# A change to a kernel

A Trainium2 kernel in raw Bass. Each change is traced through the code before it is run; then its result is given, and at the end why.

## The inputs

The reference program's inputs, by name, type and shape:

~~~text
L0_attn_x: float32 [2, 512, 256]
L0_attn_qkv_w: float32 [3072, 256]
L0_attn_qkv_b: float32 [3072]
L0_attn_out_w: float32 [256, 2048]
L0_attn_out_b: float32 [256]
L0_attn_sinks: float32 [32]
L0_ffn_ln1_w: float32 [256]
L0_ffn_wq: float32 [256, 2048]
L0_ffn_wk: float32 [256, 512]
L0_ffn_wv: float32 [256, 512]
L0_ffn_wo: float32 [2048, 256]
L0_ffn_ln2_w: float32 [256]
L0_ffn_gate_w: float32 [256, 8]
L0_ffn_w1: float32 [8, 256, 1024]
L0_ffn_w2: float32 [8, 1024, 256]
L0_ffn_w3: float32 [8, 256, 1024]
L0_c: float32 [2, 256]
L0_wmod: float32 [256, 1536]
~~~

## The kernel

This version passes the check below. Parts that the changes do not touch are left out, as marked.

~~~python
from contextlib import ExitStack
import concourse.bass as bass
from concourse import mybir
F32 = mybir.dt.float32
F32R = mybir.dt.float32r
U32 = mybir.dt.uint32
I32 = mybir.dt.int32
ALU = mybir.AluOpType
ACT = mybir.ActivationFunctionType
P = 128
BATCH, SEQ, D = 2, 512, 256
NT = BATCH * SEQ // P
TB = SEQ // P
KC = D // P
HD = 64
HALF = HD // 2
NKV, QM = 8, 4
HQ = QM * HD
QKV = HQ + 2 * HD
NE, FF = 8, 1024
# ... lines 21 to 35 left out
QUAD = 4 * TB
NQUAD = NU // QUAD
# ... lines 38 to 47 left out
def ahead(u):
    quad, m = divmod(u, QUAD)
# ... lines 50 to 75 left out
def count_items():
# ... lines 77 to 80 left out
    high = 0
    for p, item in enumerate(every):
        ITEM[item] = p + 1
        high += by_scalar(item)
        HIGH[item] = high
# ... lines 86 to 93 left out
def build(nc, x, w_attn, wo_attn, b_attn, outb, sinks, w_ffn, wo_ffn, ln1, ln2, gate, w_moe,
# ... lines 95 to 98 left out
    with ctx:
# ... lines 100 to 104 left out
        def sem(name):
            return ctx.enter_context(nc.semaphore(name))
# ... lines 107 to 132 left out
        graw = sb("graw", [P, KC, NE])
        junk = sb("junk", [P, 1])
        gw = sb("gw", [P, KC, 2 * NE], F32R)
        pick = sb_att("pick", [P, P], F32R)
        biasv = sb_att("biasv", [P, NKV * HD], F32R)
# ... lines 138 to 170 left out
        biasraw = oS[0:33, :, :].rearrange("p c n -> p (c n)")
# ... lines 172 to 203 left out
        slotr = sb("slotr", [P, 2 * NT])
        slots = sb("slots", [P, 2 * NT], U32)
# ... lines 206 to 220 left out
        earlier = tab[:, TP:TP + (NT + 1) * NT].rearrange("p (t s) -> p t s", s=NT)
# ... lines 222 to 258 left out
        ld_t = sem("ld_t")
        ld_i = sem("ld_i")
        ld_wq = sem("ld_wq")
        ld_wkv = sem("ld_wkv")
        ld_wo = sem("ld_wo")
        ld_q = sem("ld_q")
        ld_kt = sem("ld_kt")
        st_out = sem("st_out_of_stage")
        st_k = sem("st_k0")
        ld_e = [sem(f"ld_e{q}") for q in range(NPC)]
        ld_xg = sem("ld_xg")
        ld_g = [[sem(f"ld_g{i}_{t}") for t in range(NT)] for i in range(2)]
        ld_before = sem("ld_before")
        v_sel = sem("v_sel")
        a_fh = sem("a_fh")
        g_fl = sem("g_fl")
        g_tab = sem("g_tab")
        st_zero = sem("st_zero")
        st_xg = sem("st_xg")
        st_y = sem("st_y")
        st_z = sem("st_z")
        st_res = sem("st_res")
        v_seq = sem("v_seq")
        v_pad = sem("v_pad")
        v_cb = sem("v_cb")
        v_mod = sem("v_mod")
        v_gate = sem("v_gate")
        v_stat = sem("v_stat")
        v_aggr = sem("v_aggr")
        v_var = sem("v_var")
        v_h = sem("v_h")
# ... lines 290 to 295 stand in the diff
        v_pl = sem("v_pl")
        v_os = sem("v_os")
        v_ye = sem("v_ye")
        v_u = sem("v_u")
        v_lmax = sem("v_lmax")
        v_pick = sem("v_pick")
        v_slot = sem("v_slot")
        v_out = sem("v_out")
        a_sq = sem("a_sq")
        a_ec = sem("a_ec")
        a_root = sem("a_root")
        a_rt = sem("a_rt")
        a_bias = sem("a_bias")
        a_trig = sem("a_trig")
        a_k0 = sem("a_k0")
        a_pj = sem("a_pj")
        a_exp = sem("a_exp")
        a_es = sem("a_es")
        a_ph = sem("a_ph")
        a_oh = sem("a_oh")
        a_hth = sem("a_hth")
        g_seq = sem("g_seq")
        g_zero = sem("g_zero")
        g_pad = sem("g_pad")
        g_x = sem("g_x")
        a_wqh = sem("a_wqh")
        g_wq = sem("g_wq")
        a_wkvh = sem("a_wkvh")
        g_wkv = sem("g_wkv")
        a_woh = sem("a_woh")
        g_wo = sem("g_wo")
# ... lines 327 to 366 left out
        def apart(eng):
            eng.nop(nofuse=True)
        def first_pass_of(eng, e):
            return eng.value_load(base_i[0:1, bass.ds(e, 1)], min_val=e, max_val=MAXP)
        def last_passes_of(eng):
            eng.wait_ge(v_slot, 2)
            return eng.value_load(last_i[0:1, 0:1], min_val=1, max_val=MAXP)
        def experts(eng, begin, one, of=range(NE)):
# ... lines 375 to 390 left out
        def _(sp):
            def load_wq(g):
                wait(sp, g_wq, g)
# ... lines 394 to 403 left out
            def load_wkv(quad, which):
                wait(sp, g_wkv, 2 * quad + which)
                four = (w_attn if quad < NQUAD // 2 else w_ffn)[4 * (quad % 2):4 * (quad % 2) + 4]
                for k in range(KC):
                    at = k * QKV + HQ + which * HD
                    for r in range(2):
                        src = four[:, :, at + r * HALF:at + (r + 1) * HALF].rearrange("g p d -> p g d")
                        if which == 0 and quad < NQUAD // 2:
                            dst = wkvraw[:, k, r * P:(r + 1) * P].rearrange("p (g d) -> p g d", g=4)
                        else:
                            dst = wkvraw[:, k, :].rearrange("p (g r d) -> p g r d", g=4, r=2)[:, :, r, :]
                        sp.dma_start(dst, src).then_inc(ld_wkv, 16)
# ... lines 416 to 441 left out
            def store_k(quad):
                slot = quad % 2
                if quad == 0:
                    sp.wait_ge(v_k0, 3)
# ... lines 446 to 465 left out
                                     src[32 * i:32 * i + 32, :, b % 2, :]).then_inc(ld_kt, 16)
                else:
                    m, r = divmod(i, 2)
                    for b in range(2):
                        sp.dma_start(kT[64 * b:64 * b + 64, g % 2, :, :].bitcast(F32),
                                     src[64 * r:64 * r + 64, :, m, :]).then_inc(ld_kt, 16)
            def load_expert(e, pieces):
                gone = first_pass_of(sp, e - 1) if e > 1 else None
                for q in pieces:
                    if e == 1:
                        sp.wait_ge(w_pl, q + 1) if q < NPC - 2 else sp.wait_ge(w_lo, 3 * (q - 5))
                    elif e > 1:
                        sp.wait_ge(w_lo, 6 * gone + q + 1) if q < NPC - 2 else sp.wait_ge(w_pl, 2 * gone + q - 1)
                    sp.dma_start(raw_piece(q), w_moe[e, :, q * PC:(q + 1) * PC]).then_inc(ld_e[q], 16)
            sp.dma_start(cS[:, :], cT).then_inc(ld_s, 16)
            wm = wmod.rearrange("p k (c n) -> p k c n", c=3)
            ws = wmod_s.rearrange("p k (c n) -> p k c n", c=3)
            sp.dma_start(ws[:, :, 0, :], wm[:, :, 0, :]).then_inc(ld_c, 16)
            def load_x(b):
                sp.dma_start(xN[:, b * TB:(b + 1) * TB, :], x[b].rearrange("(t p) d -> p t d", p=P)).then_inc(ld_x[b], 16)
            load_x(0)
            load_wq(0)
            for dst, src in ((costok, rope_cos), (sintok, rope_sin)):
                sp.dma_start(dst[:, :, :], src).then_inc(ld_t, 16)
            sp.dma_start(idn[:, :], ident).then_inc(ld_i, 16)
            load_wkv(0, 0)
            load_x(1)
            for dst, src in ((sink_b, sinks), (outb_b, outb), (ln1_b, ln1), (ln2_b, ln2), (ids, expert_ids)):
                sp.dma_start(dst[:, :], src.partition_broadcast(P)).then_inc(ld_k, 16)
            load_wkv(0, 1)
# ... lines 496 to 511 stand in the diff
            def step_window(u):
                quad, m = divmod(u, QUAD)
                g = 4 * quad
                if m == 0:
                    if quad:
                        store_q(g + 1)
                        place_k(g + 1)
                        place_q(g + 1)
                    else:
                        place_k(1)
                if m == 2:
                    load_wq(g + 4)
                if m == 3:
                    load_wo(g + 1)
                if m == 4:
                    load_wkv(quad + 2, 0)
                    store_q(g + 2)
                    place(g + 2)
                if m == 6:
                    load_wq(g + 5)
                if m == 7:
                    load_wo(g + 2)
                    store_q(g + 3)
                if m == 8:
                    place(g + 3)
                if m == 10:
                    store_k(quad + 1)
                    load_wq(g + 6)
                if m == 11:
                    load_wo(g + 3)
                if m == 12:
                    place_k(g + 4)
                    load_wkv(quad + 2, 1)
# ... lines 545 to 551 left out
            def step_causal(u):
                quad, m = divmod(u, QUAD)
# ... lines 554 to 562 left out
                if m == 4:
                    place(g + 2)
                    if quad + 2 < NQUAD:
                        load_wkv(quad + 2, 0)
# ... lines 567 to 582 left out
                if m == 12:
                    if more:
                        place(g + 4)
                    if quad + 2 < NQUAD:
                        load_wkv(quad + 2, 1)
# ... lines 588 to 591 left out
            for u in range(NU):
                if u < 2 * SEGU - QUAD // 2:
# ... lines 594 to 599 left out
            sp.wait_ge(v_slot, 1)
# ... lines 601 to 617 left out
        def _(pool):
            G = nc.gpsimd
            GA, GB = modb[:, :, 2 * D:3 * D], modb[:, :, 5 * D:6 * D]
            gsign = cB[:, :, :].rearrange("p n q -> p (n q)").rearrange("p (b d) -> p b d", b=BATCH)
            done = [0]
            def link(ins):
                done[0] += 1
                ins.then_inc(g_seq, 1)
                pool.wait_ge(g_seq, done[0])
            def gate_rows(m, piece):
                if piece == 0:
                    link(G.tensor_scalar(gsign, m, 0.0, 2.0, ALU.is_ge, ALU.mult))
                elif piece == 1:
                    link(G.tensor_scalar(gsign, gsign, 1.0, None, ALU.subtract))
                elif piece == 2:
                    link(G.tensor_tensor(m, m, gsign, ALU.mult))
                elif piece == 3:
                    link(G.tensor_scalar(m, m, 0.25, None, ALU.max))
                else:
                    link(G.tensor_tensor(m, m, gsign, ALU.mult))
            def low_wq(g):
                pool.wait_ge(a_wqh, g + 1)
                apart(pool)
                G.tensor_tensor(wql[:, g % 2, :, :], wqraw[:, :, :], wqh[:, g % 2, :, :], ALU.subtract).then_inc(g_wq, 1)
            def low_wkv(quad, which):
                pool.wait_ge(a_wkvh, 2 * quad + which + 1)
                apart(pool)
                G.tensor_tensor(wkvl[:, which, :, :], wkvraw[:, :, :], wkvh[:, which, :, :], ALU.subtract).then_inc(g_wkv, 1)
            def low_wo(g):
                pool.wait_ge(a_woh, g + 1)
                apart(pool)
                G.tensor_tensor(wol[:, g % 2, :], woraw[:, :], woh[:, g % 2, :], ALU.subtract).then_inc(g_wo, 1)
            def low_weights(u):
                quad, m = divmod(u, QUAD)
# ... lines 652 to 661 left out
            def rope_sum(pair):
                pool.wait_ge(v_pj, ITEM[pair + (1,)])
                apart(pool)
                G.tensor_tensor(tmp[:, 0, :], tmp[:, 0, :], tmp[:, 1, :], ALU.subtract).then_inc(r_sum, 1)
                G.tensor_tensor(tmp[:, 2, :], tmp[:, 2, :], tmp[:, 3, :], ALU.add).then_inc(r_sum, 1)
            def rope_low(pair):
                n = TURN[pair]
                for r in range(2):
                    pool.wait_ge(a_rh, 2 * n - 1 + r)
                    apart(pool)
                    G.tensor_tensor(st[:, 1, r, :], tmp[:, 2 * r, :], st[:, 0, r, :], ALU.subtract).then_inc(g_pl, 1)
            def out_low(u):
                pool.wait_ge(a_oh, u + 1)
                apart(pool)
                G.tensor_tensor(ol[:, u % 2, :], oS[:, u % 2, :], oh[:, u % 2, :], ALU.subtract).then_inc(g_ol, 1)
            def spread(u):
                pool.wait_ge(v_rden, u + 1)
                wait(pool, s_rx, u)
                apart(pool)
                G.tensor_copy(rdenx[:, :].rearrange("p (h d) -> p h d", h=QM),
                              rden[:, u % 4, :].unsqueeze(2).broadcast_to([P, QM, HD])).then_inc(g_rx, 1)
            def residual(t):
                pool.wait_ge(v_ye, t + 1)
                apart(pool)
                link(G.tensor_tensor(yN[:, t, :], yN[:, t, :], GA[:, t // TB, :], ALU.mult))
                G.tensor_tensor(xN[:, t, :], xN[:, t, :], yN[:, t, :], ALU.add).then_inc(g_x, 1)
            def tables(piece):
                if piece == 0:
                    pool.wait_ge(v_pj, ITEM["q", NG // 2 - 1, 1])
                    link(G.memset(iota[:, 0:1], 0.0))
                elif piece < 10:
                    n = 1 << (piece - 1)
                    m = min(2 * n, TP)
                    link(G.tensor_scalar(iota[:, n:m], iota[:, 0:m - n], float(n), None, ALU.add))
                elif piece == 10:
                    link(G.tensor_scalar(bound, iota[:, 0:NT], float(TP), None, ALU.mult))
                    link(G.memset(bound[:, 0:1], -1.0))
                else:
                    for t in range(NT):
                        G.tensor_scalar(earlier[:, t, :], iota[:, 0:NT], float(t), None, ALU.is_lt)
                    G.memset(earlier[:, NT, :], 1.0).then_inc(g_tab, 1)
# ... lines 703 to 705 left out
                    out_low(u - 4)
                if seg == 2 and 8 <= r < 20:
                    tables(r - 8)
                if seg in (1, 2) and 3 <= r < 3 + TB:
                    residual(TB * (seg - 1) + r - 3)
                if turns(u - 1):
                    rope_low(ahead(u - 1)[:2])
                if u < NU:
                    low_weights(u)
                if turns(u):
                    rope_sum(ahead(u)[:2])
                if 0 <= u - 1 < NU:
                    spread(u - 1)
                if u == SEGU - 1:
                    rows = yg.rearrange("(t p) d -> p t d", p=P)
                    first, end = (MAXT + 2) * 7 // 8, MAXT + 2
                    pool.dma_start(rows[:, first:end, :], sq[:, :].unsqueeze(1).broadcast_to([P, end - first, D]))\
                        .then_inc(st_y, 16)
                if seg in (0, 2) and 20 <= r < 25:
                    gate_rows(GA if seg == 0 else GB, r - 20)
            G.memset(sq[:, :], 0.0).then_inc(g_zero, 1)
            pads = vpad[:, :, :, :, 0:8 * HD].rearrange("p a c t (g x) -> p (a c t) g x", x=2 * HD)[:, :, :, 0:HD]
            G.memset(pads.bitcast(F32), 0.0)
            G.memset(vpad[:, :, :, :, 8 * HD:9 * HD].rearrange("p a c t x -> p (a c t) x").bitcast(F32), 0.0).then_inc(g_pad, 1)
            low_wq(0)
            low_wkv(0, 0)
            pool.dma_start(graw[:, :, :], gate).then_inc(ld_p, 16)
            b_v = b_attn.rearrange("(g c) -> g c", c=QKV)[:, HQ + HD:QKV].partition_broadcast(33)
            pool.dma_start(biasraw.rearrange("p (g d) -> p g d", g=NKV), b_v).then_inc(ld_p, 16)
            for dst, src in ((mcau[:, 0:2 * P], mask_causal[:, 0:2 * P]), (mcau[:, 2 * P:4 * P], mask_win)):
# ... lines 736 to 741 stand in the diff
            low_wkv(1, 0)
            rope_low(("q", 1))
            for u in range(NU + 5):
                step(u)
            pool.wait_ge(s_Y, NU)
            pool.wait_ge(v_h, 4 * TB + NT)
            for t in range(NT):
                pool.wait_ge(a_fh, t + 1)
                apart(pool)
                G.tensor_tensor(fl[:, t, :], rows_of(t), fh[:, t, :], ALU.subtract).then_inc(g_fl, 1)
            for q in range(NPC - 2):
                pool.wait_ge(w_hi, q + 1)
                apart(pool)
                at = slice(q * PC, (q + 1) * PC)
                G.tensor_tensor(wgt_lo[0][:, at], raw_piece(q), wgt_hi[0][:, at], ALU.subtract).then_inc(w_pl, 1)
            pool.wait_ge(v_slot, 1)
            pool.wait_ge(st_zero, 16 * 14)
            for t in range(NT):
                for i in range(2):
                    n = i * NT + t
                    G.indirect_dma_start(xg[:, :], bass.IndirectOffsetOnAxis(ap=slots[:, n:n + 1], axis=0),
                                         rows_of(t), None).then_inc(st_xg, 16)
            def load_tokens(i):
                pool.dma_start(xin[:, :, :], xg[bass.ds(i * TP, XT * P), :].rearrange("(j p) d -> p j d", p=P))\
                    .then_inc(ld_xg, 16)
            def low_piece(e, i, q):
                pool.wait_ge(w_hi, NPC * i + NPC + q + 1)
                apart(pool)
                at = slice(q * PC, (q + 1) * PC)
                G.tensor_tensor(wgt_lo[(e + 1) % 2][:, at], raw_piece(q), wgt_hi[(e + 1) % 2][:, at], ALU.subtract)\
                 .then_inc(w_pl, 1)
            def results(e, i, j, ahead):
                pool.wait_ge(a_yo, i + 1)
                pool.wait_ge(v_yo, i + 1)
                apart(pool)
# ... lines 777 to 783 left out
            def tokens(e, i, j, ahead):
                pool.wait_ge(s_x, i + 2)
                apart(pool)
# ... lines 787 to 790 left out
            experts(pool, lambda e, first: apart(pool), results, range(NE - 1))
            pool.wait_ge(v_slot, 2)
            for i in range(2):
# ... lines 794 to 797 left out
                else:
                    experts(pool, lambda e, first: apart(pool), tokens, range(NE - 1, NE))
                    pool.wait_ge(st_z, 32 * last_passes_of(pool) + 48)
                apart(pool)
                for t in range(NT):
                    n = i * NT + t
                    if i == 0:
                        pool.wait_ge(m_gate, NF * first + t + 1)
                        apart(pool)
                    G.indirect_dma_start(rows_of(t) if i == 0 else second[:, t, :], None, yg[:, :],
# ... lines 808 to 810 left out
        def _(pe):
            mm = nc.tensor.matmul
            turn = nc.tensor.transpose
            def modulation(n):
                c, b = n // BATCH, n % BATCH
                if b == 0:
                    pe.wait_ge(ld_c, 16) if c == 0 else pe.wait_ge(ld_m, 16)
                wait(pe, v_mod, n - 1)
                for k in range(KC):
                    last = mm(psS[n % 2][:, :], cB[:, k * BATCH + b, :], wmod_s[:, k, c * 512:(c + 1) * 512],
                              start=(k == 0), stop=(k == KC - 1))
                last.then_inc(s_mod, 1)
# ... lines 823 to 831 left out
                return bank_of(item)
            def project_q(g, i):
                ps = begin_item(("q", g, i))
                seg = g // NKV
                pe.wait_ge(g_wq, g + 1)
                pe.wait_ge(v_pj, ITEM["f", 2 * seg + 1, 0])
                b = seg % BATCH
                n = 0
                for k in range(KC):
                    for w, a in ((wqh, hTh), (wqh, hTl), (wql, hTh)):
                        n += 1
                        last = mm(ps[:, :], w[:, g % 2, k, i * P:(i + 1) * P], a[:, k, b * SEQ:(b + 1) * SEQ], start=(n == 1), stop=(n == 3 * KC))
                last.then_inc(s_pj, 1)
            def project_k(quad, i):
                ps = begin_item(("k", quad, i))
                seg = quad // 2
                pe.wait_ge(g_wkv, 2 * quad + 1)
                pe.wait_ge(v_pj, ITEM["f", 2 * seg + 1, 0])
                b = seg % BATCH
                n = 0
                for k in range(KC):
                    for w, a in ((wkvh, hTh), (wkvh, hTl), (wkvl, hTh)):
                        n += 1
                        last = mm(ps[:, :], w[:, 0, k, i * P:(i + 1) * P], a[:, k, b * SEQ:(b + 1) * SEQ], start=(n == 1), stop=(n == 3 * KC))
                last.then_inc(s_pj, 1)
            def project_v(quad, t):
                ps = begin_item(("v", quad, t))
                seg = quad // 2
                pe.wait_ge(g_wkv, 2 * quad + 2)
                pe.wait_ge(v_pj, ITEM["f", 2 * seg + 1, 0])
                at = (seg % BATCH * TB + t) * P
# ... lines 863 to 870 stand in the diff
                        last = mm(ps[:, 0:4 * HD], a[:, k, at:at + P], w[:, 1, k, :],
                                  start=(n == 1), stop=(n == 3 * KC and not bias))
                if bias:
                    c = quad % 2 * 4 * HD
                    last = mm(ps[:, 0:4 * HD], pick[:, :], biasv[:, c:c + 4 * HD], start=False, stop=True)
                last.then_inc(s_pj, 1)
            def turn_features(n):
                ps = begin_item(("f", n, 0))
                pe.wait_ge(v_h, 2 * n + 2)
                for k in range(KC):
                    for i in range(2):
                        last = turn(ps[:, (2 * k + i) * P:(2 * k + i + 1) * P],
                                    hb[:, (2 * n + i) % TB, k * P:(k + 1) * P], idn[:, :])
                last.then_inc(s_pj, 1)
            def project(item):
                kind, index, part = item
                if kind == "q":
                    project_q(index, part)
                elif kind == "k":
                    project_k(index, part)
                elif kind == "v":
                    project_v(index, part)
                else:
                    turn_features(index)
            def scores(u, j):
                h = QM * u + j
                wait(pe, v_max, h - 1)
                g = u // TB
                if j == 0 and u % TB == 0:
                    pe.wait_ge(ld_q, 64 * (g + 1))
                    pe.wait_ge(ld_kt, 64 * min(g + 1, NG // 2) + 32 * max(g + 1 - NG // 2, 0))
# ... lines 902 to 921 left out
            def values(u, k):
                kt = KT[u] + k + 1
                if k == 0:
                    wait(pe, v_os, u)
                    if u % QUAD < TB:
                        pe.wait_ge(v_pj, ITEM["v", u // QUAD, u % TB])
# ... lines 928 to 988 left out
                if now:
                    scores(u, 2)
                if u - 3 < NU:
                    turn_scale(u - 3)
                if nk > 1:
                    turn_probs(u - 2, 1)
                if now:
                    scores(u, 3)
                if now and ahead(u):
                    project(ahead(u))
                if nk > 2:
                    turn_probs(u - 2, 2)
                if nk > 1:
                    values(u - 2, 0)
                if nk > 2:
                    values(u - 2, 1)
                if nk > 3:
                    turn_probs(u - 2, 3)
                out_project(u - 5)
                if nk > 3:
                    values(u - 2, 2)
            pe.wait_ge(v_cb, KC * BATCH)
            modulation(0)
            modulation(1)
            turn_trig()
            for n in range(2):
                turn_features(n)
            for i in range(2):
                project_q(0, i)
            for i in range(2):
# ... lines 1019 to 1027 stand in the diff
                if u < 2 * SEGU:
                    step_window(u)
                else:
                    step_causal(u)
            def logits(t):
                n = 0
                for k in range(KC):
                    for a in (hTh, hTl):
                        n += 1
                        last = mm(psS[0][:, t * 2 * NE:(t + 1) * 2 * NE], a[:, k, t * P:(t + 1) * P], gw[:, k, :],
                                  start=(t == 0 and n == 1), stop=(n == 2 * KC), skip_group_check=True)
                last.then_inc(s_rt, 1)
            pe.wait_ge(v_gate, 1)
            pe.wait_ge(v_pj, ITEM["f", 9, 0])
            pe.wait_ge(v_max, QM * NU)
            for t in range(TB):
                logits(t)
            pe.wait_ge(v_pl, KT[NU])
            pe.wait_ge(v_os, NU)
            for t in range(TB, NT):
                pe.wait_ge(v_h, 4 * TB + t + 1)
                for k in range(KC):
                    last = turn(turned[t - TB][:, k * P:(k + 1) * P], rows_of(t)[:, k * P:(k + 1) * P], idn[:, :])
                last.then_inc(s_ht, 1)
            for t in range(TB, NT):
                pe.wait_ge(v_htl, t - TB + 1)
                logits(t)
            pe.wait_ge(v_pick, 1)
            pe.wait_ge(ld_before, 16)
            picks = picked[:, :, :].rearrange("p t e -> p (t e)")
            mm(psO[:, 0:NT * NE], before_s[:, :], picks, start=True, stop=True)
# ... lines 1059 to 1095 left out
            def begin(e, first):
# ... lines 1097 to 1103 left out
                apart(pe)
# ... lines 1105 to 1136 left out
            pe.wait_ge(v_slot, 1)
# ... lines 1138 to 1144 left out
        def _(act):
# ... lines 1146 to 1150 left out
            def high(item):
                kind, index, part = item
                act.wait_ge(s_pj, ITEM[item])
                ps = bank_of(item)
                if kind == "f":
                    at = index % TB * 2 * P
                    copy(hTh[:, :, at:at + 2 * P], ps[:, :].rearrange("p (k n) -> p k n", k=KC)).then_inc(a_pj, 1)
                elif kind == "v":
                    if index >= 2:
                        act.wait_ge(s_PV, KT[QUAD * (index - 1)])
                    if index == 0 and part == 0:
                        act.wait_ge(g_pad, 1)
                    dst = vpad[:, index % 2, 0, part, HD:9 * HD].rearrange("p (g x) -> p g x", x=2 * HD)[:, :, 0:HD]
                    copy(dst, ps[:, 0:4 * HD].rearrange("p (g d) -> p g d", g=4)).then_inc(a_pj, 1)
                else:
                    if part == 0:
                        act.wait_ge(st_out, OUT[PAIR[kind, index] - 1])
                    copy(st[:, 0, part, :], ps[:, :]).then_inc(a_pj, 1)
# ... lines 1169 to 1248 left out
            def high_weights(u):
                quad, m = divmod(u, QUAD)
# ... lines 1251 to 1267 left out
            def step_window(u):
# ... lines 1269 to 1282 left out
                if item and by_scalar(item):
                    high(item)
# ... lines 1285 to 1290 left out
            def step_causal(u):
# ... lines 1292 to 1311 left out
                if now and ahead(u):
                    high(ahead(u))
# ... lines 1314 to 1321 left out
            def load_bias(j):
                for r in range(2):
                    at = j * HD + r * HALF
                    act.dma_start(bq[32 * j:32 * j + 32, r, :], b_q[at:at + HALF, :], allow_slow_non_contiguous=True).then_inc(ld_k, 16)
                    at = HQ + r * HALF
                    act.dma_start(bk[32 * j:32 * j + 32, r, :], b_q[at:at + HALF, j::4], allow_slow_non_contiguous=True).then_inc(ld_k, 16)
            load_bias(0)
            act.wait_ge(ld_s, 16)
            nc.scalar.activation(cE[:, :], cS[:, :], ACT.Exp, scale=-1.0).then_inc(a_ec, 1)
            act.wait_ge(a_ec, 1)
            nc.scalar.activation(junk[:, :], cE[:, 0:1], ACT.Sqrt)
            load_bias(1)
            high_wq(0)
            root(0, 0)
            act.wait_ge(ld_t, 32)
            for i, src in ((0, costok), (1, sintok)):
                copy(tmp[:, 2 + i, :].rearrange("p (t j d) -> p t j d", t=TB, j=4),
                     src[:, :, HALF:HD].unsqueeze(2).broadcast_to([P, TB, 4, HALF])).then_inc(a_trig, 1)
            load_bias(2)
            load_bias(3)
            high_wkv(0, 0)
            high(("f", 0, 0))
            for i, dst in ((0, cosT), (1, sinT)):
                act.wait_ge(s_trig, i + 1)
                copy(dst[:, :], psY[i][:, :]).then_inc(a_trig, 1)
            high(("f", 1, 0))
            act.wait_ge(g_zero, 1)
            high_wkv(0, 1)
            root(1, 1)
            act.wait_ge(ld_p, 16 * 4)
            act.wait_ge(v_pad, 1)
# ... lines 1353 to 1362 stand in the diff
            high_wkv(1, 0)
            rope_high(("q", 1))
            for u in range(NU + 5):
                if u < 2 * SEGU:
                    step_window(u)
                else:
                    if u == NU:
                        nc.scalar.activation(junk[:, :], ones[:, 0:1], ACT.Sqrt)
                    step_causal(u)
            def features_hi(t):
                act.wait_ge(v_h, 4 * TB + t + 1)
                copy(fh[:, t, :], rows_of(t)).then_inc(a_fh, 1)
            root(7, 1)
            for t in range(TB):
                features_hi(t)
            for t in range(TB, NT):
                act.wait_ge(s_ht, t - TB + 1)
                copy(hTh[:, :, t * P:(t + 1) * P], turned[t - TB][:, 0:D].rearrange("p (k n) -> p k n", k=KC)).then_inc(a_hth, 1)
            for t in range(TB, NT):
                features_hi(t)
            def split_hi(e, q):
                act.wait_ge(ld_e[q], 16 * (e + 1))
                copy(wgt_hi[e % 2][:, q * PC:(q + 1) * PC], raw_piece(q)).then_inc(w_hi, 1)
            def tokens_hi(i):
                act.wait_ge(s_x, i + 1)
                for k in range(KC):
                    copy(xTh[:, k, :], psTr[k][:, 0:TP]).then_inc(a_x, 1)
            def output(i):
                act.wait_ge(m_dn, i + 1)
                copy(ysbT[:, 0, :], psD[0][:, 0:TP]).then_inc(a_yd, 1)
            def store(i, first=None, j=None):
# ... lines 1394 to 1401 left out
            def begin(e, first):
                begun[0] = first
                apart(act)
# ... lines 1405 to 1432 left out
            apart(act)
        @block.vector
        def _(dve):
            V = nc.vector
            reached = {}
            def link(ins, signal=v_seq):
                reached[signal.name] = reached.get(signal.name, 0) + 1
                ins.then_inc(signal, 1)
                dve.wait_ge(signal, reached[signal.name])
            def modulation_rows(n):
                c, b = n // BATCH, n % BATCH
                dve.wait_ge(s_mod, n + 1)
                V.tensor_copy(modb[:, b, c * 512:(c + 1) * 512], psS[n % 2][:, :]).then_inc(v_mod, 1)
            SA, CA, GA, SB, CB, GB = (modb[:, :, i * D:(i + 1) * D] for i in range(6))
            def modulate(dst, src, t, c, s):
                b = t // TB
                link(V.scalar_tensor_tensor(dst, src[:, t, :], mv[:, t, 0:1], c[:, b, :], ALU.subtract, ALU.mult))
                return V.scalar_tensor_tensor(dst, dst, rs[:, t:t + 1], s[:, b, :], ALU.mult, ALU.add)
# ... lines 1451 to 1453 left out
            def mean_square(n, at):
                dve.wait_ge(a_sq, n)
                link(V.tensor_scalar(vare[:, at], ssq[:, at], 1.0 / D, EPS, ALU.mult, ALU.add), v_var)
            def aggregate(tiles, at):
# ... lines 1458 to 1462 left out
                link(V.tensor_scalar(vare[:, at], mv[:, at, 1], EPS, None, ALU.add), v_var)
            def rope(pair, part):
# ... lines 1465 to 1474 left out
                apart(dve)
                V.scalar_tensor_tensor(dst[:, 2 * part, :] if part == 0 else dst[:, 2, :], ps[:, :], bias, cosT[:, :],
                                       ALU.add, ALU.mult)
                ins = V.scalar_tensor_tensor(dst[:, 3, :] if part == 0 else dst[:, 1, :], ps[:, :], bias, sinT[:, :],
                                             ALU.add, ALU.mult)
                ins.then_inc(v_pj, 1)
            def low(item):
# ... lines 1482 to 1484 left out
                if kind == "f":
                    at = index % TB * 2 * P
                    V.tensor_tensor(hTl[:, :, at:at + 2 * P], ps[:, :].rearrange("p (k n) -> p k n", k=KC),
                                    hTh[:, :, at:at + 2 * P], ALU.subtract).then_inc(v_pj, 1)
                elif kind == "v":
                    lo, hi = (vpad[:, index % 2, c, part, HD:9 * HD].rearrange("p (g x) -> p g x", x=2 * HD)[:, :, 0:HD]
                              for c in (1, 0))
                    V.tensor_tensor(lo, ps[:, 0:4 * HD].rearrange("p (g d) -> p g d", g=4), hi, ALU.subtract).then_inc(v_pj, 1)
                else:
                    V.tensor_tensor(st[:, 1, part, :], ps[:, :], st[:, 0, part, :], ALU.subtract).then_inc(v_pj, 1)
# ... lines 1495 to 1499 left out
            def mask_max(u, j):
# ... lines 1501 to 1505 left out
                apart(dve)
                V.tensor_tensor_reduce(probs(u, j), psS[j % 2][:, 0:n], mcau[:, SEQ - n:], -SCALE, 3e38,
                                       ALU.add, ALU.min, nmax[:, u % 4, j:j + 1]).then_inc(v_max, 1)
            def sink_in(u):
# ... lines 1510 to 1512 left out
                V.tensor_tensor(esin[:, u % 4, :], sink_b[:, g * QM:(g + 1) * QM], nmax[:, u % 4, :], ALU.add).then_inc(v_es, 1)
            def denominator(u):
                dve.wait_ge(a_exp, QM * (u + 1))
                d = sums
                if windowed(u):
                    dve.wait_ge(a_es, u + 1)
                    V.tensor_tensor(den[:, u % 4, :], sums[:, u % 4, :], esink[:, u % 4, :], ALU.add).then_inc(v_den, 1)
# ... lines 1520 to 1522 left out
            def probs_lo(u, k):
                kt = KT[u] + k + 1
                dve.wait_ge(a_ph, kt)
                V.tensor_tensor(pTl[:, kt % 2, :], psX[kt % 2][:, :], pTh[:, kt % 2, :], ALU.subtract).then_inc(v_pl, 1)
# ... lines 1527 to 1531 left out
            def take_y(n):
# ... lines 1533 to 1536 left out
                V.tensor_tensor(yN[:, tile, :], src, outb_b[:, :] if seg < 2 else yN[:, tile, :], ALU.add).then_inc(v_ye, 1)
            def between(u):
# ... lines 1539 to 1548 left out
                if seg in (1, 2):
# ... lines 1550 to 1556 left out
                    if r in (9, 10):
                        if r == 9:
                            finish_root(2 * seg, at)
                        for i in range(2):
                            t = b * TB + 2 * (r - 9) + i
                            modulate(yN[:, t, :], xN, t, CB, SB).then_inc(v_u, 1)
# ... lines 1563 to 1630 left out
            link(V.tensor_scalar(cD[:, :], cE[:, :], 1.0, None, ALU.add))
# ... lines 1632 to 1641 left out
            def first_rows(b):
                modulation_rows(b)
                dve.wait_ge(v_mod, b + 1)
                link(V.tensor_scalar(CA[:, b, :], CA[:, b, :], 1.0, None, ALU.add))
            statistics(0)
            first_rows(0)
            finish_root(0, slice(0, TB))
            for t in range(TB):
                modulate(hb[:, t, :], xN, t, CA, SA).then_inc(v_h, 1)
            low(("f", 0, 0))
            low(("f", 1, 0))
            first_rows(1)
            statistics(1)
            link(V.memset(biasv[:, :].bitcast(F32), 0.0), v_pad)
            link(V.memset(pick[:, :].bitcast(F32), 0.0))
            for row in (0, 32):
                link(V.tensor_copy(pick[row:row + 1, :], ones[row:row + 1, :]))
            finish_root(1, slice(TB, NT))
            dve.wait_ge(ld_k, 16 * (N_CONST + 16))
            dve.wait_ge(a_trig, 4)
            def rope_both(pair):
                for part in range(2):
                    rope(pair, part)
                dve.wait_ge(v_pj, ITEM[pair + (1,)])
                for r, op in ((0, ALU.subtract), (1, ALU.add)):
                    V.tensor_tensor(tmp[:, 2 * r, :], tmp[:, 2 * r, :], tmp[:, 2 * r + 1, :], op).then_inc(r_sum, 1)
            rope_both(("q", 0))
            rope(("k", 0), 0)
            rope(("k", 0), 1)
            dve.wait_ge(v_pj, ITEM["k", 0, 1])
            V.tensor_tensor(tmp0[:, 0, :], tmp0[:, 0, :], tmp0[:, 1, :], ALU.subtract).then_inc(v_k0, 1)
            V.tensor_tensor(tmp0[:, 2, :], tmp0[:, 2, :], tmp0[:, 3, :], ALU.add).then_inc(v_k0, 1)
            for r in range(2):
# ... lines 1675 to 1693 stand in the diff
                if u < 2 * SEGU:
                    step_window(u)
                else:
                    step_causal(u)
            at = slice(TB, NT)
            mean_square(4 * TB, at)
            parts = psS[0][:, 0:NT * 2 * NE].rearrange("p (t c e) -> p t e c", c=2, e=NE)
            def best(tiles):
                dve.wait_ge(s_rt, tiles[-1] + 1)
                of = slice(tiles[0], tiles[-1] + 1)
                link(V.tensor_reduce(logit[:, of, :], parts[:, of], mybir.AxisListType.X, ALU.add))
                for t in tiles:
                    last = V.max(top[:, t, :], logit[:, t, :])
                link(last)
                for t in tiles:
                    last = V.max_index(topi[:, t, :], top[:, t, :], logit[:, t, :])
                link(last)
            best(range(TB))
            finish_root(7, at)
            for t in range(TB, NT):
                expert_features(t)
            for t in range(TB, NT):
                dve.wait_ge(a_hth, t - TB + 1)
                V.tensor_tensor(hTl[:, :, t * P:(t + 1) * P], turned[t - TB][:, 0:D].rearrange("p (k n) -> p k n", k=KC),
                                hTh[:, :, t * P:(t + 1) * P], ALU.subtract).then_inc(v_htl, 1)
            dve.wait_ge(v_htl, TB)
            dve.wait_ge(g_tab, 1)
            link(V.tensor_copy(boundp, bound))
            best(range(TB, NT))
            link(V.tensor_copy(topf, topi[:, :, :]))
            link(V.tensor_tensor(cc[:, :, :, :], ids[:, :].unsqueeze(1).unsqueeze(1).broadcast_to([P, 2, NT, NE]),
                                 topf[:, :, 0:2].rearrange("p t i -> p i t").unsqueeze(3).broadcast_to([P, 2, NT, NE]), ALU.is_equal))
            link(V.tensor_reduce(picked[:, :, :], cc[:, :, :, :].rearrange("p i t e -> p t e i"), mybir.AxisListType.X, ALU.add), v_pick)
            dve.wait_ge(s_rank, 1)
            totals = psP[:, 0:NT * NE].rearrange("p (t e) -> p e t", e=NE)
            sums9 = parts9[:, :].rearrange("p (t e s) -> p t e s", e=NE, s=NT)
            link(V.tensor_tensor(sums9, totals.unsqueeze(1).broadcast_to([P, NT + 1, NE, NT]),
                                 earlier.unsqueeze(2).broadcast_to([P, NT + 1, NE, NT]), ALU.mult))
            link(V.tensor_reduce(runs[:, :, :], sums9, mybir.AxisListType.X, ALU.add))
            link(V.tensor_tensor(slotf[:, :, :], psO[:, 0:NT * NE].rearrange("p (t e) -> p t e", e=NE), runs[:, 0:NT, :], ALU.add))
            link(V.tensor_tensor(above[:, :, :], runs[:, NT, :].unsqueeze(2).broadcast_to([P, NE, NT]),
                                 boundp.unsqueeze(1).broadcast_to([P, NE, NT]), ALU.is_gt))
            link(V.tensor_reduce(ntil, above[:, :, :], mybir.AxisListType.X, ALU.add))
            sums1 = parts9[:, 0:(NE + 1) * NE].rearrange("p (e s) -> p e s", s=NE)
            link(V.tensor_tensor(sums1, ntil.unsqueeze(1).broadcast_to([P, NE + 1, NE]), earlier, ALU.mult))
            link(V.tensor_reduce(bases, sums1, mybir.AxisListType.X, ALU.add))
            link(V.tensor_copy(base_i[:, :], bases))
            link(V.scalar_tensor_tensor(based, bases[:, 0:NE].unsqueeze(1).broadcast_to([P, NT, NE]), float(TP),
# ... lines 1742 to 1751 stand in the diff
            link(V.tensor_scalar(slots_out[:, :], order[:, :, :].rearrange("p i t -> p (i t)"), float(TP), None, ALU.add),
                 v_slot)
            link(V.tensor_tensor(logit[:, :, :], logit[:, :, :], top[:, :, 0:1].broadcast_to([P, NT, NE]), ALU.subtract), v_lmax)
            dve.wait_ge(a_rt, 1)
            link(V.tensor_reduce(prs[:, :], pr[:, :, :], mybir.AxisListType.X, ALU.add))
            link(V.reciprocal(prr[:, :], prs[:, :]))
            link(V.tensor_tensor(pr[:, :, :], pr[:, :, :], prr[:, :].unsqueeze(2).broadcast_to([P, NT, NE]), ALU.mult))
            for t in range(NT):
                last = V.max(top[:, t, :], pr[:, t, :])
            link(last)
            link(V.tensor_tensor(tops[:, :], top[:, :, 0], top[:, :, 1], ALU.add))
            link(V.reciprocal(topr[:, :], tops[:, :]))
            link(V.tensor_tensor(topw[:, :, :], top[:, :, 0:2], topr[:, :].unsqueeze(2).broadcast_to([P, NT, 2]), ALU.mult))
            def shares():
                link(V.tensor_tensor(order[:, 0, :], s0, s1, ALU.is_lt))
                link(V.tensor_tensor(order[:, 1, :], s0, s1, ALU.is_gt))
                for i in range(2):
                    link(V.tensor_tensor(share[:, i, :], topw[:, :, 0], order[:, i, :], ALU.mult))
                    link(V.tensor_tensor(slotr[:, 0:NT], topw[:, :, 1], order[:, 1 - i, :], ALU.mult))
                    link(V.tensor_tensor(share[:, i, :], share[:, i, :], slotr[:, 0:NT], ALU.add))
            def split_lo(e, q, done):
                at = slice(q * PC, (q + 1) * PC)
                dve.wait_ge(w_hi, done + q + 1)
                V.tensor_tensor(wgt_lo[e % 2][:, at], raw_piece(q), wgt_hi[e % 2][:, at], ALU.subtract).then_inc(w_lo, 1 if e else 3)
            def tokens_lo(i):
                for k in range(KC):
                    dve.wait_ge(a_x, KC * i + k + 1)
                    last = V.tensor_tensor(xTl[:, k, :], psTr[k][:, 0:TP], xTh[:, k, :], ALU.subtract)
                last.then_inc(v_x, 1)
            def output(i):
                dve.wait_ge(m_dn, i + 1)
# ... lines 1783 to 1792 left out
            def begin(e, first):
                begun[0] = first
                apart(dve)
            def one(e, i, j, ahead):
                output(i)
                for f in range(NF):
# ... lines 1799 to 1802 left out
                    V.tensor_tensor(gTl[:, f % NR, :], gated[:, f % 2, :], gTh[:, f % NR, :], ALU.subtract).then_inc(m_gl, 1)
# ... lines 1804 to 1818 left out
            for t in range(NT):
                dve.wait_ge(ld_g[0][t], 16)
                link(V.scalar_tensor_tensor(yN[:, t, :], rows_of(t), share[:, 0, t:t + 1], yN[:, t, :], ALU.mult, ALU.add))
            for t in range(NT):
                b = t // TB
                dve.wait_ge(ld_g[1][t], 16)
                link(V.scalar_tensor_tensor(yN[:, t, :], second[:, t, :], share[:, 1, t:t + 1], yN[:, t, :], ALU.mult, ALU.add))
                link(V.tensor_tensor(yN[:, t, :], yN[:, t, :], GB[:, b, :], ALU.mult))
                V.tensor_tensor(xN[:, t, :], xN[:, t, :], yN[:, t, :], ALU.add).then_inc(v_out, 1)
def _tables():
# ... lines 1829 to 1835 left out
    high = half * math.log(icl / (alpha * 2 * math.pi)) / math.log(theta)
    ramp = np.clip((np.arange(half, dtype=np.float32) - low) / (high - low), 0.0, 1.0)
# ... lines 1838 to 1847 left out
    before = np.where(j <= i, NEG, 0.0)
# ... lines 1849 to 1902 left out
~~~

## The check

Each version is built for the chip and then run in the instruction-level simulator with its race detector on. The run must end, and the outputs must be finite and agree with the reference within bounds. A version can fail by a data race, a semaphore race, a deadlock, NaN or inf, wrong values, a read of memory that it has not written, or a refusal by the build. The simulator fills memory that was never written with NaN and refuses most reads of bytes that still belong to an earlier tile. The race detector takes semaphore waits and drains, with what follows from them, as order. Queue order serves between TensorE's matmuls and transposes, except in the row-tile case below; on another engine it does not order a compute instruction's write after an earlier compute instruction's read, whatever the distance. It also counts as data races, when nothing orders them, two engines on one PSUM bank and 32-partition quadrant, reads included; two matmuls from different row tiles of one tiling mode into one bank and quadrant; and two Pool instructions in which different Q7 cores both read or both write the same 16 partitions, the cores being counted from each operand's start partition. A wait on an engine's compute instruction covers its earlier compute instructions. Most reads of SBUF or PSUM bytes last written under another tensor's name are refused, padding included.

## Change 1, to the kernel above

~~~diff
--- before.py
+++ after.py
@@ -290,6 +290,7 @@
         v_htl = sem("v_htl")
         v_pj = sem("v_pj")
         v_k0 = sem("v_k0")
+        g_bias = sem("g_bias")
         v_max = sem("v_max")
         v_den = sem("v_den")
         v_rden = sem("v_rden")
@@ -496,16 +497,16 @@
             load_wq(1)
             sp.dma_start(ws[:, :, 1:3, :], wm[:, :, 1:3, :]).then_inc(ld_m, 16)
             load_wo(0)
+            load_wkv(1, 0)
             load_wq(2)
             store_q(0)
             store_k(0)
             place_q(0)
             place_k(0)
-            load_wkv(1, 0)
             load_wq(3)
+            load_wkv(1, 1)
             store_q(1)
             place_q(1)
-            load_wkv(1, 1)
             def place(g):
                 place_k(g)
                 place_q(g)
@@ -736,6 +737,11 @@
                 pool.dma_start(dst, src).then_inc(ld_p, 16)
             low_wkv(0, 1)
             low_wq(1)
+            pool.wait_ge(a_bias, 1)
+            pool.wait_ge(g_wq, 2)
+            apart(pool)
+            G.tensor_tensor(biasv[32:33, :], biasraw[32:33, :], biasv[32:33, :], ALU.subtract).then_inc(g_bias, 1)
+            pool.wait_ge(g_bias, 1)
             rope_low(("q", 0))
             low_wq(2)
             low_wo(0)
@@ -863,8 +869,7 @@
                 n = 0
                 bias = seg < 2
                 if bias and quad == 0 and t == 0:
-                    pe.wait_ge(a_bias, 1)
-                    pe.wait_ge(v_k0, 4)
+                    pe.wait_ge(g_bias, 1)
                 for k in range(KC):
                     for w, a in ((wkvh, hTh), (wkvh, hTl), (wkvl, hTh)):
                         n += 1
@@ -1019,9 +1024,11 @@
                 project_k(0, i)
             for t in range(TB):
                 project_v(0, t)
+            for n in range(2, 4):
+                modulation(n)
             for i in range(2):
                 project_q(1, i)
-            for n in range(2, 6):
+            for n in range(4, 6):
                 modulation(n)
             pe.wait_ge(v_mod, 3 * BATCH)
             for u in range(NU + 5):
@@ -1353,10 +1360,12 @@
             copy(biasv[0:33, :], biasraw).then_inc(a_bias, 1)
             high_wq(1)
             rope_high(("q", 0))
+            for t in range(2):
+                high(("v", 0, t))
             for r in range(2):
                 act.wait_ge(v_k0, 1 + r)
                 copy(st0[:, 0, r, :], tmp0[:, 2 * r, :]).then_inc(a_k0, 1)
-            for t in range(TB):
+            for t in range(2, TB):
                 high(("v", 0, t))
             high_wq(2)
             high_wo(0)
@@ -1675,19 +1684,22 @@
                 dve.wait_ge(a_k0, r + 1)
                 last = V.tensor_tensor(st0[:, 1, r, :], tmp0[:, 2 * r, :], st0[:, 0, r, :], ALU.subtract)
             last.then_inc(v_k0, 1)
-            dve.wait_ge(a_bias, 1)
-            V.tensor_tensor(biasv[32:33, :], biasraw[32:33, :], biasv[32:33, :], ALU.subtract).then_inc(v_k0, 1)
             for t in range(TB):
                 low(("v", 0, t))
+            for n in range(2, 4):
+                modulation_rows(n)
             rope_both(("q", 1))
-            for n in range(2, 6):
+            for n in range(4, 6):
                 modulation_rows(n)
             dve.wait_ge(ld_p, 16 * 4)
-            dve.wait_ge(v_mod, 6)
-            link(V.tensor_scalar(CB, CB, 1.0, None, ALU.add))
-            link(V.tensor_copy(gw[:, :, 0:NE], graw[:, :, :]))
-            link(V.tensor_tensor(gw[:, :, NE:2 * NE], graw[:, :, :], gw[:, :, 0:NE], ALU.subtract), v_gate)
+            def gates():
+                dve.wait_ge(v_mod, 6)
+                link(V.tensor_scalar(CB, CB, 1.0, None, ALU.add))
+                link(V.tensor_copy(gw[:, :, 0:NE], graw[:, :, :]))
+                link(V.tensor_tensor(gw[:, :, NE:2 * NE], graw[:, :, :], gw[:, :, 0:NE], ALU.subtract), v_gate)
             for u in range(NU + 5):
+                if u == QUAD // 2:
+                    gates()
                 if u == 2 * SEGU:
                     dve.wait_ge(v_max, QM * u)
                     link(V.memset(mcau[:, 2 * P:3 * P], 0.0))
@@ -1742,10 +1754,10 @@
                                         slotf[:, :, :], ALU.mult, ALU.add))
             link(V.tensor_tensor(chosen[:, :, :, :], based.unsqueeze(1).broadcast_to([P, 2, NT, NE]), cc[:, :, :, :], ALU.mult))
             link(V.tensor_reduce(slotr[:, :], chosen[:, :, :, :].rearrange("p i t e -> p (i t) e"), mybir.AxisListType.X, ALU.add))
+            link(V.tensor_copy(slots[:, :], slotr[:, :]), v_slot)
             link(V.tensor_reduce(order[:, 0, :], slotr[:, :].rearrange("p (i t) -> p t i", i=2), mybir.AxisListType.X, ALU.min))
             for t in range(NT):
                 V.tensor_scalar(sel[:, t, :], iota[:, :], order[:, 0, t:t + 1], None, ALU.is_equal).then_inc(v_sel, 1)
-            link(V.tensor_copy(slots[:, :], slotr[:, :]), v_slot)
             s0, s1 = slotr[:, 0:NT], slotr[:, NT:2 * NT]
             link(V.tensor_tensor(order[:, 1, :], s0, s1, ALU.max))
             link(V.tensor_copy(last_i[:, :], ntil[:, NE - 1:NE]))
~~~

### Trace

1. Hunks in order.
   - A new semaphore `g_bias`.
   - SP: `load_wkv(1, 0)` goes before `load_wq(2)` and `load_wkv(1, 1)` goes before `store_q(1)`. Touches `wkvraw`, `ld_wkv`, `g_wkv`.
   - Pool: the bias low part `biasv[32:33, :]` is formed after `low_wq(1)`. Touches `biasv`, `biasraw` (a view of `oS`), `a_bias`, `g_wq`, `g_bias`.
   - PE, `project_v`: waits `a_bias` 1 and `v_k0` 4 become `g_bias` 1.
   - PE start: modulations 2 and 3 go before `project_q(1, i)`. Touches `psS`, `s_mod`, `v_mod`.
   - ACT: `high(("v", 0, 0))` and `high(("v", 0, 1))` go before the two `st0` copies. Touches `vpad`, `a_pj`, `a_k0`.
   - DVE start: the bias subtract goes, rows 2 and 3 go before `rope_both(("q", 1))`, and the gate block becomes `gates()` at u = 8. Touches `modb`, `gw`, `v_k0`, `v_gate`.
   - DVE end: the `slots` copy with `v_slot` goes before `order` and `sel`.

2. SP loads: can the earlier ones hang? `load_wkv(1, 0)` does `wait(sp, g_wkv, 2)`. The second increment is Pool's `low_wkv(0, 1)`, which comes before `low_wq(1)`, and the ACT `high_wkv(0, 1)` behind it comes before the bias copy. Neither needs a later SP load. `load_wkv(1, 1)` waits for 3, which is `low_wkv(1, 0)`. Pool reaches it after `low_wq(2)` and `low_wo(0)`, whose loads precede it on SP, and ACT reaches `high_wkv(1, 0)` before `rope_high(("q", 1))`. Neither side needs `store_q(1)`. Each reload of `wkvraw` follows the Pool read, and that read itself followed the ACT read through `a_wkvh`. This closes.

3. The Pool bias instruction. Operands are `[1, 512]` at partition 32, all in SBUF, so the Trainium skill's bar on GpSimd touching PSUM is not met.
   - Does it run among 128-partition Pool instructions with another core mapping? Counted from start partition 32, core 0 serves it, while core 2 serves partitions 32–47 of a full tile. The Trainium skill's GPSIMD page says consecutive Pool instructions are no barrier between cores.
   - Before it stands `pool.wait_ge(g_wq, 2)`. `low_wq(0)` and `low_wq(1)` make exactly 2, and the wait covers all earlier Pool compute instructions. After it stands `pool.wait_ge(g_bias, 1)`, ahead of `rope_low(("q", 0))`. Both sides are ordered.

4. Its data. `biasv` is memset by DVE with `v_pad`; ACT waits `v_pad` 1 and `ld_p` 64 and copies rows 0–32 with `a_bias`; Pool waits `a_bias` 1. So both inputs exist. The output overlays the second input element for element.
   - Does ACT depend on this Pool instruction before `a_bias`? No: the copy comes before `high_wq(1)`, and `low_wq(1)` already needed `a_wqh` 2.
   - `biasraw` lies in `oS`: can the first attention output overwrite row 32 too soon? That output needs `values`, which PE issues after `project_v(0, 0)`, and that waited for `g_bias` 1. Closed.

5. What did `v_k0` 4 cover for PE besides row 32? It covered `pick`, written by DVE with `link(V.memset(pick...))` and two copies on `v_seq`. These come after the `v_pad` increment, so the chain `v_pad`, `a_bias`, `g_bias` does not cover them. Is `pick` still ordered before `mm(ps[:, 0:4 * HD], pick[:, :], ...)`?
   - Item positions at the start are f0 = 1, f1 = 2, q0 = 3 and 4, k0 = 5 and 6, v(0,0) = 7. `begin_item` must hold PE until the last item in that bank is drained; its lines are left out.
   - With up to four rotating banks, item 7 waits for item 3 or later. Items 3 to 6 are drained by `rope`, which DVE issues after the linked `pick` copies. The order then stands. Five or more banks would open it, but `psS` takes modulation and `psY` takes the trig turns, out of eight banks in all.

6. ACT order against DVE: can it deadlock? DVE does `dve.wait_ge(a_k0, r + 1)` before any `low(("v", 0, t))`. ACT now gives `a_k0` only after `high(("v", 0, 1))`, which needs `s_pj` 8.
   - With one projection bank, PE's item 8 would wait for `low(("v", 0, 0))` and the cycle would close.
   - With two, item 8 waits for item 6, `rope(("k", 0), 1)`, which DVE issues before its `a_k0` wait. Item 9 would wait for item 7, and `high(("v", 0, 2))` stays after the `st0` copies.
   - The bank is chosen by `bank_of(item)`, whose lines are left out. A choice that takes the item points to at least two, and the split at two tiles is the largest that two banks permit.
   - Neither tile otherwise needs `st0`: the first waits for `g_pad` 1 and `g_bias` 1, neither dependent on DVE's `a_k0`. The order of `a_pj` increments stays v0, v1, v2, v3.

7. `v_k0` now ends at 3. `store_k(0)` waits for 3, ACT for 1 and 2. The printed wait for 4 is removed with its increment.

8. Modulation. PE: v(0,3), modulation 2 (`v_mod` ≥ 1), 3 (≥ 2), `project_q(1, i)`, 4 (≥ 3), 5 (≥ 4), then `v_mod` 6. DVE: v lows, rows 2 and 3, `rope_both(("q", 1))`, rows 4 and 5. The orders agree. `psS[0]` is rewritten by 4 only after row 2 was read. `ld_m` was issued before SP's later waits. No cycle.

9. `gates()` at u = 8. With two quads to a segment, `CB` is first used by `between` at u = 32 + 9, on DVE after linked instructions. `gw` is read by `logits` behind `v_gate` 1. `graw` and `gw` have their own `sb` tensors, and `ld_p` 64 is still waited for before the loop. Pool's `gate_rows(GA)` at u = 20 follows `spread` waits on `v_rden`, which come after the rows on DVE. `gsign` overwrites `cB` there; all modulations finished before the PE loop. Closed.

10. `slots` earlier. `slotr` is complete through its link. Pool's indirect DMAs into `xg` wait for `v_slot` 1 and read only `slots` and rows. `base_i` for register loads was linked earlier; `last_i` sits before the second `v_slot`, as `last_passes_of` requires. Does anything lose cover of `sel`? It has its own `v_sel`; its PE readers are in lines left out. On DVE, `order[:, 1, :]` is disjoint from the `order[:, 0, :]` that `sel` reads, and the following links cover those reads before `shares` rewrites it.

11. Weighing. The printed lines give no certain failure. The riskiest changes are ACT's early v tiles, which rest on two projection banks, and the loss of the `pick` cover, which rests on four or fewer. Two to four banks satisfy both. The new Pool access is closed by `pool.wait_ge(g_wq, 2)` and `pool.wait_ge(g_bias, 1)`. The forecast is a pass, with deadlock at step 6 as the main alternative.

Verdict before the run: it passes the check (chance of passing: 79 in 100).

### Result

The version passed the check. It also gave the right result on a Trainium2 chip.

## Why change 1 passed

A near version failed with a data race:

~~~text
RaceCondition: Serialization hazard (Pool instruction with Q7 core 2 reading SBUF partitions 32-47 then Pool instruction with Q7 core 0 reading SBUF partitions 32-47): the earlier instruction is Pool instruction #16 and engine Pool is only synchronized with Pool instructions through #10 when the current instruction issues; two Q7 cores both reading, or both writing, the same 16 SBUF partitions at the same time can corrupt data and hang the Pool engine (seen on trn2 hardware). Make the Pool engine wait for the earlier instruction's completion before it issues the current one.
Earlier instruction:
[cut]
~~~

From that version to this one:

~~~diff
--- before.py
+++ after.py
@@ -739,5 +739,8 @@
             low_wq(1)
             pool.wait_ge(a_bias, 1)
+            pool.wait_ge(g_wq, 2)
+            apart(pool)
             G.tensor_tensor(biasv[32:33, :], biasraw[32:33, :], biasv[32:33, :], ALU.subtract).then_inc(g_bias, 1)
+            pool.wait_ge(g_bias, 1)
             rope_low(("q", 0))
             low_wq(2)
~~~

The riskiest place is the moved bias subtract, now a Pool instruction: `G.tensor_tensor(biasv[32:33, :], biasraw[32:33, :], biasv[32:33, :], ALU.subtract)`. By the check, Pool cores are counted from each operand's start partition, so core 0 serves partitions 32-47 here, while core 2 serves them in the 128-partition `low_wq(1)` just before.

`pool.wait_ge(g_wq, 2)` keeps it right: `low_wq(0)` and `low_wq(1)` give exactly 2, and by the check a wait on a compute instruction covers the engine's earlier compute instructions. `pool.wait_ge(g_bias, 1)` does the same towards `rope_low(("q", 0))`.

The near version lacked both waits and the `apart(pool)`. Its message names core 2 reading partitions 32-47, then core 0 reading them, with Pool synchronized only through #10 while the earlier instruction is #16. Core 0 reads partitions 32-47 only through an operand that starts at partition 32, and the bias subtract is the only printed Pool instruction with one, so it is the later instruction. The earlier one is a full-height read before it; the message as printed does not say which. The wait on `a_bias` orders ACT's copy, not Pool's own `low_wq(1)`. A version with only the first wait is not run.

The rule comes from the check and the message; the Trainium skill's GPSIMD page adds that consecutive Pool instructions are no barrier between cores. In the kernel before the change, DVE did this subtract, so no Q7 core was involved.

The trace in hindsight. Step 3 decided it: core 0 against core 2 at partitions 32–47, with both waits. Steps 5 and 6 rested on the left-out `begin_item` and `bank_of`: "Two to four banks satisfy both" was a conditional guess. The pass settles, for the simulator, that the early v tiles do not deadlock and that `pick` stays ordered; the bank count itself stays unprinted. The `sel` readers in step 10 were also left out. Recounted: f0 and f1, then q0 at 3 and 4, k0 at 5 and 6, v(0,0) at 7.

To carry over. When a subtract on a few partitions moves to Pool at a nonzero start partition, count the Q7 cores from that start and check for a Pool completion wait on both sides against full-height neighbours.
